# A change to a kernel

A Trainium2 kernel in raw Bass. Each change is traced through the code before it is run; then its result is given, and at the end why.

## The inputs

The reference program's inputs, by name, type and shape:

~~~text
L0_attn_x: float32 [4, 1024, 256]
L0_attn_miu_x: float32 [1, 1, 256]
L0_attn_lam: float32 [5, 1, 1, 256]
L0_attn_A: float32 [256, 160]
L0_attn_Bp: float32 [5, 32, 256]
L0_attn_td_miu: float32 [1, 1, 256]
L0_attn_tdA: float32 [256, 64]
L0_attn_tdB: float32 [64, 256]
L0_attn_u: float32 [4, 64]
L0_attn_Wk: float32 [256, 256]
L0_attn_Wv: float32 [256, 256]
L0_attn_Wr: float32 [256, 256]
L0_attn_Wo: float32 [256, 256]
L0_attn_Wg1: float32 [256, 160]
L0_attn_Wg2: float32 [160, 256]
L0_attn_gamma: float32 [256]
L0_attn_beta: float32 [256]
L0_ffn_Wr: float32 [256, 8]
L0_ffn_br: float32 [8]
L0_ffn_W1: float32 [8, 256, 512]
L0_ffn_b1: float32 [8, 512]
L0_ffn_W2: float32 [8, 512, 256]
L0_ffn_b2: float32 [8, 256]
~~~

## The kernel

This version passes the check below. Parts that the changes do not touch are left out, as marked.

~~~python
from contextlib import ExitStack
import numpy as np
import concourse.bass as bass
from concourse import mybir
F32 = mybir.dt.float32
F32R = mybir.dt.float32r
I32 = mybir.dt.int32
U32 = mybir.dt.uint32
ALU = mybir.AluOpType
ACT = mybir.ActivationFunctionType
AX = mybir.AxisListType
P = 128
NB, T, C = 4, 1024, 256
TOK = NB * T
CC = C // P
HEAD = 64
H2 = P // HEAD
NT = TOK // P
NCH = T // P
HID, E = 512, 8
HC = HID // P
LORA, NS = 32, 5
# ... lines 23 to 29 left out
UB = NB // 2
UN = UB * P
# ... lines 32 to 51 stand in the diff
NLEV = len(LEVELS)
NPAIR = NLEV + 1
LSTEP = 512 // (CC * UB)
NGROW = 7
NJ = 2 * NB
TC5 = NS * P
CSN, CRN = 64, 64
def seq(u, c):
    return 2 * c + u
# ... lines 61 to 67 stand in the diff
            return ctx.enter_context(nc.sbuf_tensor(name, shape, dt))
        xnT = sb("xnT", [P, CC, NB, T + 1])
        w1 = sb("w1", [P, E * CC * HID])
        w2 = sb("w2", [P, E * HC * C])
        b1c = sb("b1c", [P, E * HC])
        bst = sb("bst", [P, NS, C], F32R)
# ... lines 74 to 80 left out
        con = sb("con", [P, NCONST])
        msk = sb("msk", [P, len(LEVELS), LEAF], U32)
        brr = sb("brr", [P, E])
        S = sb("S", [P, 2, UB * CC, P])
# ... lines 85 to 91 left out
        spare = sb("spare", [P, FT])
        of_row = sb("of_row", [P, FT, 2])
# ... lines 94 to 96 left out
        cd = sb("cd", [P, 2, NS, UN])
        mix = sb("mix", [P, 3, CC, UB, P])
        ba = sb("ba", [P, CC, UB, P])
# ... lines 100 to 102 left out
        V = sb("V", [P, 2, UB, C])
        tg = sb("tg", [P, 2, UN + UB * QT])
        tw = sb("tw", [UB * TDR, P])
        AT = sb("AT", [P, 2, H2, CC, UB, P])
        AP_ = sb("AP_", [P, H2, CC, UB, LEAF])
        Ku = sb("Ku", [P, CC, UB, P])
        sq = sb("sq", [P, UB, C])
        yn = sb("yn", [P, UB, C])
        z = sb("z", [P, UB, C])
        Kt, zT = yn, sq
        res = sb("res", [P, 2, UB, C])
        xs = sb("xs", [P, 2, C])
        xsT = sb("xsT", [P, CC, P])
        w1s = sb("w1s", [P, CC, HC, P])
        hsT = sb("hsT", [P, HC, P])
        ys = sb("ys", [P, 2, C])
        b2t = sb("b2t", [P, 2, C])
        gn2 = sb("gn2", [P, 2, UB * GROUPS])
        gv, gy = (gn2[:, n, :] for n in range(2))
        G2 = ctx.enter_context(nc.psum_tensor("G2", [P, 1024], F32))
        F2 = ctx.enter_context(nc.psum_tensor("F2", [P, 1024], F32))
        YB = ctx.enter_context(nc.psum_tensor("YB", [P, 1024], F32))
        G = [G2[:, 0:512], G2[:, 512:1024]]
        FA, FB = F2[:, 0:512], F2[:, 512:1024]
        LL = ctx.enter_context(nc.psum_tensor("LL", [P, 1024], F32))
        L = [LL[:, 0:512], LL[:, 512:1024]]
# ... lines 129 to 132 left out
        cdh_d = nc.dram_tensor("cdh_d", [LORA, CODES], F32, kind="Internal").ap()
# ... lines 134 to 146 left out
        def flat(a):
            return a.rearrange("p b n -> p (b n)")
# ... lines 149 to 155 left out
        aT = AT[:, 0].rearrange("p h c b n -> p (h c b n)")
        aT1 = AT[:, 1].rearrange("p h c b n -> p (h c b n)")
        rout = aT1[:, 0:NROUTE]
        xall = w1[:, 0:NT * C].rearrange("p (n c) -> p n c", n=NT)
        xxb = [D[:, u, :].rearrange("p (c n) -> p c n", c=CC) for u in range(2)]
        xtok = w2[:, 0:NT * C].rearrange("p (n c) -> p n c", n=NT)
        codes_f = [t[:, :, :, :, :].rearrange("p u c b n -> p (u c b n)")[:, 0:TC5] for t in (R, K)]
        cdf = cd[:, :, :, :].rearrange("p u s n -> p (u s n)")
        codes_h = [cdf[:, 2 * u * TC5:(2 * u + 1) * TC5] for u in range(2)]
        codes_l = [cdf[:, (2 * u + 1) * TC5:(2 * u + 2) * TC5] for u in range(2)]
        lgs = w1s[:, 0, :, :].rearrange("p k n -> p (k n)")[:, 0:NT * E]
        wA = tg[:, 0, 0:CC * GR].rearrange("p (c n) -> p c n", c=CC)
        wrt = w1s[:, 1, 0, 0:CC * E].rearrange("p (c n) -> p c n", c=CC)
        braw = mix[:, :, :, :, :].rearrange("p s c b n -> p (s c b n)")[:, 0:NS * C].rearrange("p (s n) -> p s n", s=NS)
        mhalf = small[:, 59:60]
# ... lines 171 to 181 left out
        def pair_of(j):
            return G if j % 2 == 0 else [FA, FB]
        def kept(d, j, t):
            return d[:, TC5 * (4 * j + t):TC5 * (4 * j + t + 1)]
# ... lines 186 to 200 stand in the diff
            at = 0 if B == 1 else sum(COLS // b for b in (1, 2, 4, 8, 16, 32, 64) if b < B)
# ... lines 202 to 210 stand in the diff
            eng.wait_ge(s["h"], NJ)
            eng.wait_ge(s["hi"], NJ)
            eng.wait_ge(s["lo"], NJ)
            eng.wait_ge(s["ls"], 1)
        def tensor_program(pe):
            def ln_transpose(j):
# ... lines 217 to 220 left out
                elif j > 1:
                    pe.wait_ge(s["sc"], j - 1)
                for cc in range(CC):
                    for t in range(4):
                        i1 = pe.transpose(pair_of(j)[cc][:, P * t:P * (t + 1)], xtok[:, 4 * j + t, cc * P:(cc + 1) * P], ident)
# ... lines 226 to 233 stand in the diff
                        i1 = pe.matmul(L[0][:, n * E:(n + 1) * E], xrow(j, 1)[:, cc, t * P:(t + 1) * P], wrt[:, cc, :], start=(cc == 0), stop=(cc == 1))
# ... lines 235 to 241 stand in the diff
                        for t in range(4):
                            i1 = pe.matmul(YB[LORA * t:LORA * (t + 1), g * P:(g + 1) * P], wA[:, cc, LORA * g:LORA * (g + 1)],
                                           xxb[j % 2][:, cc, t * P:(t + 1) * P], start=(cc == 0), stop=(cc == 1), tile_position=(0, LORA * t))
                i1.then_inc(s["hm"])
# ... lines 246 to 265 stand in the diff
                elif n == 3:
                    pe.wait_ge(s["d"], q + 1)
                else:
                    pe.wait_ge(s["m"], nth(u, c, 3))
# ... lines 270 to 273 left out
            def decay_down(u, c):
                q = seq(u, c)
                pe.wait_ge(s["x"], nth(u, c, 0))
                pe.wait_ge(s["m"], nth(u, c, 0))
# ... lines 278 to 283 left out
            def decay_up(u, c):
# ... lines 285 to 298 left out
            def key(u, c):
                q = seq(u, c)
                pe.wait_ge(s["x"], nth(u, c, 1))
                pe.wait_ge(s["d"], q + 1)
                project(u, c, "k", wk, 1).then_inc(s["km"])
# ... lines 304 to 317 left out
            def gate_down(u, c):
# ... lines 319 to 329 left out
            def level(u, c, li):
# ... lines 331 to 354 left out
            def block(u, c):
# ... lines 356 to 374 left out
            def read_out(u, c, b):
                q = seq(u, c)
                if b == 0:
                    if c == NCH - 1:
                        pe.wait_ge(s["gr"], NGROW * (q + 1))
                    pe.wait_ge(s["spread"], q + 1)
                    pe.wait_ge(s["v"], q + 1)
                    if q > 1:
# ... lines 383 to 388 stand in the diff
                    for h in range(H2):
                        i1 = pe.matmul(Y[:, at + HEAD * h:at + HEAD * (h + 1)], AT[:, u, h, cc, b, :],
                                       V[:, u, b, cc * P + h * HEAD:cc * P + (h + 1) * HEAD], start=False, stop=(h == H2 - 1))
# ... lines 392 to 431 left out
            def tokens(f):
# ... lines 433 to 440 stand in the diff
                    i1 = pe.transpose(FA[:, cc * P:(cc + 1) * P], xs[:, f % 2, cc * P:(cc + 1) * P], ident)
                i1.then_inc(s["fxt"])
                number[f] = pe.value_load(expert[0:1, f:f + 1], min_val=0, max_val=E - 1)
            def hidden(f):
                pe.wait_ge(s["fx"], f + 1)
                if f:
                    pe.wait_ge(s["fy"], f)
                pe.wait_ge(s["fw"], f + 1)
                for k in range(HC):
                    for cc in range(CC):
                        i1 = pe.matmul(FB[:, k * P:(k + 1) * P], w1s[:, cc, k, :], xsT[:, cc, :], start=(cc == 0), stop=(cc == 1))
                i1.then_inc(s["fhm"])
            def down(f):
                pe.wait_ge(s["fh"], f + 1)
                if f == 0:
                    pe.wait_ge(s["ew2"], 128)
                for k in range(HC):
                    i1 = pe.matmul(FB[:, 0:C], hsT[:, k, :], w2[:, bass.ds(number[f] * (HC * C) + k * C, C)], start=(k == 0), stop=(k == HC - 1))
                i1.then_inc(s["fym"])
            def half(h):
                u, c = h % 2, h // 2
                fa, fb, fc = tiles_of(h)
# ... lines 463 to 474 left out
                if fa is not None:
                    down(fa)
                decay_up(u, c + 1)
                level(*v, 1)
# ... lines 479 to 546 stand in the diff
            level(1, c, 0)
            tokens(LAST[0])
            level(1, c, 1)
# ... lines 550 to 576 left out
        def vector_program(dve):
# ... lines 578 to 604 left out
            def low_codes(j):
                dve.wait_ge(s["hi"], j + 1)
                if j > 1:
                    dve.wait_ge(s[f"cl{j % 2}"], CSN * (j // 2))
                dve.tensor_tensor(codes_l[j % 2].bitcast(F32R), codes_f[j % 2], codes_h[j % 2], ALU.subtract).then_inc(s["lo"])
# ... lines 610 to 614 left out
            def weights():
                dve.wait_ge(s["c2"], 80)
                dve.tensor_copy(bst[:, :, :], braw).then_inc(s["step"])
                dve.wait_ge(s["step"], 1)
                at = slice(2 * LORA, 4 * LORA)
                dve.tensor_tensor(bst[at, :, :], braw[at, :, :], bst[at, :, :].bitcast(F32), ALU.subtract).then_inc(s["bst"])
            def centred():
# ... lines 622 to 624 left out
                dve.tensor_reduce(mwv, wv3, AX.X, ALU.add).then_inc(s["step"])
                dve.wait_ge(s["step"], 2)
                dve.tensor_scalar(mwv, mwv, 1.0 / HEAD, None, ALU.mult).then_inc(s["step"])
                dve.wait_ge(s["step"], 3)
                dve.tensor_tensor(wv3, wv3, bcast(mwv, HEAD), ALU.subtract).then_inc(s["wvc"])
            def area(n):
                return flat(res[:, n // 2, :, :])[:, 256 * (n % 2):256 * (n % 2) + 256].rearrange("p (t e) -> p t e", e=E)
            ex, oh, pre, tot = (area(n) for n in range(4))
            Lg = lgs.rearrange("p (t e) -> p t e", e=E)
            m1 = small[:, 0:NT]
            tl, en = small[:, 32:40], small[:, 40:48]
            rank8 = rout[:, RANK8:RANK8 + NT * E].rearrange("p (t e) -> p t e", e=E)
# ... lines 637 to 646 stand in the diff
                dve.wait_ge(s["step"], 7)
                dve.tensor_tensor(ex, ex, bcast(m1, E), ALU.mult).then_inc(s["ve"])
                dve.wait_ge(s["ve"], NJ + 1)
                dve.tensor_reduce(prob[:, :], ex, AX.X, ALU.max).then_inc(s["ve"])
                dve.wait_ge(s["ve"], NJ + 2)
                dve.tensor_tensor(oh, ex, bcast(prob[:, :], E), ALU.is_equal).then_inc(s["ve"])
                dve.wait_ge(s["ve"], NJ + 3)
                dve.wait_ge(s["c2"], 80)
                dve.tensor_tensor(oh, oh, rank8, ALU.mult).then_inc(s["ve"])
                dve.wait_ge(s["ve"], NJ + 4)
                dve.tensor_reduce(m1, oh, AX.X, ALU.max).then_inc(s["ve"])
# ... lines 658 to 666 stand in the diff
            def tiles_of_experts():
                cnt = ex[:, NT - 1, :]
# ... lines 669 to 683 left out
            def places_of_tiles():
# ... lines 685 to 692 left out
                dve.scalar_tensor_tensor(entry[:, :], placef[:, 1, :], float(FT), placef[:, 0, :], ALU.mult, ALU.add).then_inc(s["ent"])
# ... lines 694 to 700 stand in the diff
                tno = rout[0:1, TILE_NO:TILE_NO + FT * (E - 1)].rearrange("p (j e) -> p j e", e=E - 1)
                w2c = flat(res[0:1, 1, :, :])[:, 0:FT * (E - 1)].rearrange("p (j e) -> p j e", e=E - 1)
                ef = small[0:1, 0:FT]
                dve.wait_ge(s["slot"], 1)
# ... lines 705 to 725 stand in the diff
                else:
                    dve.wait_ge(s["km"], q + 1)
                bk = bank(u, c, f"m{n}")
# ... lines 729 to 735 stand in the diff
                buf = mixture(u, c, n)
                dve.tensor_tensor(buf, buf, xunit(u, c, 1), ALU.add).then_inc(s["x"])
            def key(u, c):
                q = seq(u, c)
                dve.wait_ge(s["km"], q + 1)
                dve.wait_ge(s["d"], q + 1)
                if q > 1:
                    dve.wait_ge(s["kT"], q - 1)
                dve.scalar_tensor_tensor(flat4(K[:, u]), D[:, u, 0:COLS], 1.0, bank(u, c, "k")[:, :], ALU.min, ALU.mult).then_inc(s["k"])
            def level(u, c, li):
# ... lines 746 to 778 left out
            def levels(u, c, *of):
                for li in of:
                    level(u, c, li)
                    if li:
                        grow(u, c, LEVELS[li], li - 1)
# ... lines 784 to 826 left out
            def expert_out(f):
                dve.wait_ge(s["fym"], f + 1)
                dve.wait_ge(s["bp"], f + 1)
                if f > 1:
                    dve.wait_ge(s[f"ys{f % 2}"], 16 * (f // 2))
                dve.scalar_tensor_tensor(ys[:, f % 2, :], FB[:, 0:C], of_row[:, f, 1:2], b2t[:, f % 2, :], ALU.mult, ALU.add).then_inc(s["fy"])
            def half(h):
                u, c = h % 2, h // 2
                fa, fb, fc = tiles_of(h)
# ... lines 836 to 840 left out
                levels(*v, 0)
                mixed(u, c + 1, 2)
                if fa is not None:
# ... lines 844 to 851 stand in the diff
                add_state(u, c)
                mixed(u, c + 1, 3)
                added(u, c + 1, 3)
                variance(u, c)
                levels(*v, 3)
# ... lines 857 to 870 stand in the diff
            moments(0)
            for j in range(NJ):
# ... lines 873 to 877 left out
                if j > 1:
                    low_codes(j - 2)
                if j == 2:
                    weights()
                elif j == 4:
# ... lines 883 to 926 stand in the diff
            c = NCH - 1
            levels(1, c, 0)
            levels(1, c, 1)
# ... lines 930 to 947 left out
        def scalar_program(act):
# ... lines 949 to 954 left out
            def columns(j):
# ... lines 956 to 963 left out
                i1.then_inc(s["sc"])
            def codes(j):
                act.wait_ge(s["hm"], j + 1)
                if j > 1:
                    act.wait_ge(s["lo"], j - 1)
                act.activation(codes_f[j % 2].rearrange("p (t g) -> p t g", g=NS), YB[:, 0:TC5].rearrange("p (g t) -> p t g", g=NS), ACT.Tanh).then_inc(s["h"])
                act.wait_ge(s["h"], j + 1)
# ... lines 971 to 976 stand in the diff
                act.activation(ex, ex, ACT.Exp).then_inc(s["exp"])
            def decay_down(u, c):
                q = seq(u, c)
                act.wait_ge(s["tA"], q + 1)
                if q:
                    act.wait_ge(s["tB"], q)
                act.activation(tw[:, :], bank(u, c, "tw")[:, 0:P], ACT.Tanh).then_inc(s["tw"])
            def decay(u, c):
# ... lines 985 to 1004 left out
            def gate_down(u, c):
                q = seq(u, c)
                act.wait_ge(s["gm"], q + 1)
                if q > 1:
                    act.wait_ge(s["gg"], q - 1)
                act.activation(tg[:, u, :], bank(u, c, "tg")[:, 0:UN + UB * QT], ACT.Tanh).then_inc(s["tg"])
            def bonus(u, c):
# ... lines 1012 to 1019 left out
            def block(u, c):
                q = seq(u, c)
                act.wait_ge(s["lev"], NPAIR * (q + 1))
                if q > 1:
                    act.wait_ge(s["y"], q - 1)
                act.activation(AT[0:LEAF, u, :, :, :, LEAF:P].rearrange("p h c b n -> p (h c b) n"), pairs[0:LEAF, :, 0:LEAF], ACT.Copy).then_inc(s["big"])
            def spread(u, c):
                act.wait_ge(s["a"], NLEV * (seq(u, c) + 1))
                for k in range(P // LEAF):
                    at = slice(LEAF * k, LEAF * (k + 1))
                    i1 = act.activation(AT[at, u, :, :, :, at].rearrange("p h c b n -> p (h c b) n"),
                                        AP_[at, :, :, :, :].rearrange("p h c b n -> p (h c b) n"), ACT.Copy)
                i1.then_inc(s["spread"])
            def key_back(u, c):
                q = seq(u, c)
# ... lines 1035 to 1042 stand in the diff
                act.wait_ge(s["y"], q + 1)
                if q:
                    act.wait_ge(s["om"], q)
                act.activation(flat(sq), Y[:, :], ACT.Square).then_inc(s["sq"])
            def gated_back(u, c):
                act.wait_ge(s["zt"], seq(u, c) + 1)
                act.activation(flat(zT), Y[:, :], ACT.Copy).then_inc(s["zc"])
# ... lines 1050 to 1055 left out
            def last_bias(f):
                act.wait_ge(s[f"b2{f % 2}"], 16 * (f // 2 + 1))
                if f == 0:
                    act.wait_ge(s["back"], 16)
                act.activation(b2t[:, f % 2, :], b2t[:, f % 2, :], ACT.Copy, scale=of_row[:, f, 1:2]).then_inc(s["bp"])
            number = {}
            def tokens(f):
                act.wait_ge(s["fxt"], f + 1)
                if f:
                    act.wait_ge(s["fhm"], f)
                act.activation(xsT[:, :, :].rearrange("p c n -> p (c n)"), FA[:, 0:C], ACT.Copy).then_inc(s["fx"])
                number[f] = act.value_load(expert[0:1, f:f + 1], min_val=0, max_val=E - 1)
            def weights(f):
                if f:
                    act.wait_ge(s["fhm"], f)
                else:
                    act.wait_ge(s["ew1"], 144)
                    act.wait_ge(s["ex"], 1)
                n = act.value_load(expert[0:1, f:f + 1], min_val=0, max_val=E - 1)
                act.activation(w1s[:, :, :, :].rearrange("p c k n -> p (c k n)"), w1[:, bass.ds(n * (CC * HID), CC * HID)], ACT.Copy).then_inc(s["fw"])
            def rectified(f):
                act.wait_ge(s["fhm"], f + 1)
                if f:
                    act.wait_ge(s["fym"], f)
                for k in range(HC):
                    i1 = act.activation(hsT[:, k, :], FB[:, k * P:(k + 1) * P], ACT.Relu, bias=b1c[:, bass.ds(number[f] * HC + k, 1)])
                i1.then_inc(s["fh"])
            def half(h):
                u, c = h % 2, h // 2
                fa, fb, fc = tiles_of(h)
# ... lines 1086 to 1091 left out
                if fa is not None:
                    rectified(fa)
# ... lines 1094 to 1112 stand in the diff
                spread(*v)
                out(u, c)
            act.dma_start(vec[:, :], io["vec"]).then_inc(s["cv"], 16)
            act.dma_start(con[:, :], io["con"]).then_inc(s["cn"], 16)
            for dst, src in ((wrt, io["Wr"].rearrange("(c p) n -> p c n", p=P)),
                             (wA, io["A"].rearrange("(c p) n -> p c n", p=P)), (brr[:, :], io["br"].partition_broadcast(P))):
                act.dma_start(dst, src).then_inc(s["c1"], 16)
            act.wait_ge(s["z_pool"], 1)
            act.activation(small[:, 60:61], mhalf, ACT.Identity)
            act.wait_ge(s["omx"], 1)
            for j in range(NJ + 2):
                if j < NJ:
                    normalise(j)
                if j > 1:
                    codes(j - 2)
                if j < NJ:
                    columns(j)
            j = NJ - 1
            act.wait_ge(s["hi"], NJ)
            for t in range(4):
                act.dma_start(kept(cdh_d, j, t), codes_h[j % 2][LORA * t:LORA * (t + 1), :]).then_inc(s[f"ch{j % 2}"], 16)
# ... lines 1134 to 1157 stand in the diff
            tokens(LAST[0])
            last_bias(LAST[0])
# ... lines 1160 to 1180 left out
        def gpsimd_program(pool):
            def inverse_deviation(j):
                rs = moments_of(j)[2]
# ... lines 1184 to 1190 stand in the diff
                pool.tensor_tensor(gy, gv, mhalf[:, 0:1].broadcast_to([P, UB * GROUPS]), ALU.pow).then_inc(s["gy"])
            def tokens(f):
                if f == 0:
                    pool.wait_ge(s["srow"], 1)
# ... lines 1195 to 1202 stand in the diff
                pool.wait_ge(s[landed[-1][0]], landed[-1][1])
                landed.append((name, count))
            def expert_rows(f):
                if f == 0:
                    pool.wait_ge(s["drow"], 2)
                pool.wait_ge(s["fy"], f + 1)
                after_last_sum(f"ys{f % 2}", 16 * (f // 2 + 1))
                pool.indirect_dma_start(io["out"], bass.IndirectOffsetOnAxis(dst_row[:, f:f + 1], 0), ys[:, f % 2, :], None,
                                        compute_op=ALU.add).then_inc(s[f"ys{f % 2}"], 16)
            def attention_rows(u, c):
                pool.wait_ge(s["o"], seq(u, c) + 1)
                after_last_sum(f"st{u}", 16 * (c + 1))
                pool.dma_start(ores[c, u, :, :, :], res[:, u, :, :], accum_op=ALU.add).then_inc(s[f"st{u}"], 16)
            def half(h):
                u, c = h % 2, h // 2
                fa, fb, fc = tiles_of(h)
                if fa is not None:
                    tokens(fa + 2)
                if h:
# ... lines 1222 to 1234 stand in the diff
            pool.wait_ge(s["z_pool"], 2)
            pool.memset(S[:, :, :, :], 0.0)
            pool.memset(AP_[:, :, :, :, :], 0.0).then_inc(s["z_pool"])
# ... lines 1238 to 1255 stand in the diff
            tokens(LAST[2])
# ... lines 1257 to 1266 left out
        def sync_program(sp):
            def load(j):
                sp.dma_start(xall[:, 4 * j:4 * j + 4, :], xdr[j, :, :, :]).then_inc(s[f"x{j}"], 16)
            def keep_codes(j):
                if j < NJ - 1:
                    sp.wait_ge(s["hi"], j + 1)
                    for t in range(4):
                        sp.dma_start(kept(cdh_d, j, t), codes_h[j % 2][LORA * t:LORA * (t + 1), :]).then_inc(s[f"ch{j % 2}"], 16)
                sp.wait_ge(s["lo"], j + 1)
                for t in range(4):
                    sp.dma_start(kept(cdl_d, j, t), codes_l[j % 2][LORA * t:LORA * (t + 1), :]).then_inc(s[f"cl{j % 2}"], 16)
            def codes(u, c):
                q = seq(u, c)
                if c:
                    sp.wait_ge(s["mm"], nth(u, c - 1, 4))
                for k in range(4):
                    src = (cdl_d if k % 2 else cdh_d).rearrange("r (s b t) -> r s b t", s=NS, b=NB)
                    sp.dma_start(cd[LORA * k:LORA * (k + 1), u, :, :].rearrange("r s (b n) -> r s b n", b=UB),
                                 src[:, :, UB * u:UB * (u + 1), c * P:(c + 1) * P]).then_inc(s[f"cr{u}"], 16)
            def bias(f):
                if f > 1:
                    sp.wait_ge(s["fy"], f - 1)
                e = sp.value_load(expert[0:1, f:f + 1], min_val=0, max_val=E - 1)
                sp.dma_start(b2t[:, f % 2, :], io["b2"][bass.ds(e * C, C)].partition_broadcast(P)).then_inc(s[f"b2{f % 2}"], 16)
# ... lines 1291 to 1302 left out
            for dst, src in (
# ... lines 1304 to 1312 left out
                sp.dma_start(dst, src).then_inc(s["w"], 16)
            sp.wait_ge(s["z_pool"], 2)
            sp.dma_start(xn_d[0:1, :], hsT[0:1, 0:CC, :]).then_inc(s["xk"], 16)
            sp.dma_start(tile_d.rearrange("(p f) o -> p (f o)", f=FT), hsT[:, 0:1, 0:2 * FT]).then_inc(s["tz"], 16)
            for j in range(NJ):
                sp.wait_ge(s["xna"], j + 1)
# ... lines 1319 to 1338 stand in the diff
            for k in range(NCH):
                at = slice(NB * P * k, NB * P * (k + 1))
                sp.dma_start(io["out"][at, :], io["x"][at, :]).then_inc(s["out"], 16)
            sp.dma_start(io["out"][TOK:TOK + P, :], io["x"][0:P, :]).then_inc(s["out"], 16)
# ... lines 1343 to 1346 left out
            sp.wait_ge(s["out"], 16 * (NCH + 1))
            sp.wait_ge(s["st0"], 16 * NCH)
            sp.wait_ge(s["st1"], 16 * NCH)
# ... lines 1350 to 1356 left out
def constants():
    con = np.zeros((P, NCONST), np.float32)
    con[:, IDN:IDN + P] = np.eye(P)
    a = np.arange(P)
    rout = np.zeros((P, NROUTE), np.float32)
    con[:, TRI:TRI + P] = a[:, None] < a[None]
    con[:, ONE:ONE + P] = 1
    rout[:, RANK8:RANK8 + NT * E] = np.tile(E - np.arange(E), NT)
# ... lines 1365 to 1372 stand in the diff
        at = (s == t) if B == 0 else (s // (2 * B) == t // (2 * B)) & (s % (2 * B) < B) & (t % (2 * B) >= B)
        msk[:, n, 0:LEAF if B == 0 else LEAF // 2] = at if B == 0 else at.reshape(P, -1, 2, B)[:, :, 1].reshape(P, LEAF // 2)
    return con, rout, msk
def kernel(**inp):
# ... lines 1377 to 1379 left out
    con, rout, msk = constants()
# ... lines 1381 to 1392 left out
    io = {k: nc.dram_tensor(f"in_{k}", v.shape, mybir.dt.from_np(v.dtype), kind="ExternalInput").ap()
          for k, v in arrays.items()}
    io["out"] = nc.dram_tensor("out", (TOK + P, C), F32, kind="ExternalOutput").ap()
# ... lines 1396 to 1398 left out
~~~

## The check

Each version is built for the chip and then run in the instruction-level simulator with its race detector on. The run must end, and the outputs must be finite and agree with the reference within bounds. A version can fail by a data race, a semaphore race, a deadlock, NaN or inf, wrong values, a read of memory that it has not written, or a refusal by the build. The simulator fills memory that was never written with NaN and refuses most reads of bytes that still belong to an earlier tile. The race detector takes semaphore waits and drains, with what follows from them, as order. Queue order serves between TensorE's matmuls and transposes, except in the row-tile case below; on another engine it does not order a compute instruction's write after an earlier compute instruction's read, whatever the distance. It also counts as data races, when nothing orders them, two engines on one PSUM bank and 32-partition quadrant, reads included; two matmuls from different row tiles of one tiling mode into one bank and quadrant; and two Pool instructions in which different Q7 cores both read or both write the same 16 partitions, the cores being counted from each operand's start partition. A wait on an engine's compute instruction covers its earlier compute instructions. Most reads of SBUF or PSUM bytes last written under another tensor's name are refused, padding included.

## Change 1, to the kernel above

~~~diff
--- before.py
+++ after.py
@@ -32,20 +32,20 @@
 QT = P // 4
 NU = 2 * NCH
 FT = (TOK + E * (P - 1)) // P
-EACH = [2 + h % 2 for h in range(NU - 2)]
+EACH = [0 if h == 0 else 2 if h > 3 and h % 3 == 1 else 3 for h in range(NU - 2)]
 FIRST = [sum(EACH[:h]) for h in range(NU - 1)]
 LAST = list(range(FIRST[-1], FT))
 MX, TDM, UU, LAM = [CC * n for n in range(4)]
 NVEC = LAM + CC * NS
 IDN, TRI, ONE = 0, P, 2 * P
-NCONST = 3 * P
+SPARE = 3 * P
+NCONST = SPARE + 1
 RANK8 = 0
 TILE_AT = RANK8 + E * NT
 TILE_NO = TILE_AT + E * NT
 IOTA = TILE_NO + FT * (E - 1)
 ROW = IOTA + P
-SPARE = ROW + NT
-NROUTE = SPARE + FT
+NROUTE = ROW + NT
 CODES = NS * TOK
 COLS = CC * UN
 CHUNK_TOT = sum(COLS // B for B in (1, 2, 4, 8, 16, 32, 64))
@@ -61,7 +61,7 @@
 def other(u, c):
     return (1, c) if u == 0 else (0, c + 1)
 def nth(u, c, n):
-    return 2 * n + u + 1 if c == 0 else 5 * seq(u, c) + n + 1
+    return 5 * seq(u, c) + n + 1
 def program(nc, io):
     with ExitStack() as ctx:
         def sb(name, shape, dt=F32):
@@ -186,15 +186,9 @@
         def xunit(u, c, shift):
             return xnT[:, :, UB * u:UB * (u + 1), c * P + shift:c * P + shift + P]
         def mixture(u, c, n):
-            if (u, c) == (1, 0):
-                return (yn, z, sq)[n % 3][:, :, :].rearrange("p b n -> p (b n)").rearrange("p (c b n) -> p c b n", c=CC, b=UB)
             return mix[:, n % 3, :, :, :]
         def mixed_in(u, c, n, cc):
             return mixture(u, c, n)[:, cc, :, :].rearrange("p b n -> p (b n)")
-        def steps(u, c):
-            if (u, c) == (1, 0):
-                return xs[:, :, :].rearrange("p t c -> p (t c)").rearrange("p (c b n) -> p c b n", c=CC, b=UB)
-            return ba[:, :, :, :]
         def tiles_of(h):
             return ([None] * 3 + list(range(FIRST[h], FIRST[h] + EACH[h])))[-3:]
         def totals(u, B):
@@ -202,9 +196,9 @@
             return D[:, u, at:at + COLS // B]
         USE = {n: i for i, n in enumerate(("m0", "m1", "tw", "m2", "d", "k", "m3", "v", "m4", "r", "tg"))}
         def bank(u, c, name):
-            return [FA, FB][USE[name] % 2] if (u, c) == (1, 0) else G[(USE[name] + u) % 2]
+            return G[(USE[name] + u) % 2]
         def both(u, c):
-            return (F2 if (u, c) == (1, 0) else G2)[:, :].rearrange("p (b n) -> p b n", b=UB)
+            return G2[:, :].rearrange("p (b n) -> p b n", b=UB)
         def setup_done(eng):
             eng.wait_ge(s["sc"], NJ)
             eng.wait_ge(s["hm"], NJ)
@@ -226,8 +220,6 @@
                 i1.then_inc(s["tr"])
             def ln_logits(j):
                 pe.wait_ge(s["tc"], j + 1)
-                if j == 0:
-                    pe.wait_ge(s["c1"], 48)
                 for t in range(4):
                     n = 4 * j + t
                     for cc in range(CC):
@@ -235,7 +227,9 @@
                 i1.then_inc(s["lg"])
             def ln_codes(j):
                 pe.wait_ge(s["xx"], j + 1)
-                if j:
+                if j == 0:
+                    pe.wait_ge(s["c1"], 48)
+                else:
                     pe.wait_ge(s["h"], j)
                 for g in range(NS):
                     for cc in range(CC):
@@ -246,20 +240,19 @@
             def counts():
                 oh = flat(res[:, 0, :, :])[:, 256:512]
                 pe.wait_ge(s["step"], 8)
-                pe.matmul(FA[:, 0:NT * E], con[:, TRI:TRI + P], oh, start=True, stop=True)
-                pe.matmul(FB[:, 0:NT * E], con[:, ONE:ONE + P], oh, start=True, stop=True).then_inc(s["cnt"])
+                pe.matmul(L[1][:, 0:NT * E], con[:, TRI:TRI + P], oh, start=True, stop=True)
+                pe.matmul(L[1][:, NT * E:2 * NT * E], con[:, ONE:ONE + P], oh, start=True, stop=True).then_inc(s["cnt"])
             def mixed(u, c, n):
                 q = seq(u, c)
                 if n == 0:
                     pe.wait_ge(s[f"cr{u}"], CRN * (c + 1))
-                    if q > 1:
+                    if q:
                         pe.wait_ge(s["r"], q)
-                        if q == 2:
-                            pe.wait_ge(s["tg"], 1)
-                    elif q:
-                        pe.wait_ge(s["step"], 9)
+                    else:
+                        pe.wait_ge(s["bst"], 1)
+                        pe.wait_ge(s["sc"], NJ - 1)
                 elif n == 1:
-                    if q > 1:
+                    if q:
                         pe.wait_ge(s["tg"], q)
                 elif n == 2:
                     pe.wait_ge(s["m"], nth(u, c, 1))
@@ -383,6 +376,8 @@
                         pe.wait_ge(s["S_new"], q - 1)
                     if q:
                         pe.wait_ge(s["zc"], q)
+                    else:
+                        pe.wait_ge(s["z_pool"], 4)
                 for cc in range(CC):
                     at = b * C + cc * P
                     pe.matmul(Y[:, at:at + P], R[:, u, cc, b, :], S[:, u, b * CC + cc, :], start=True, stop=False)
@@ -433,8 +428,6 @@
                 pe.wait_ge(s[f"xs{f % 2}"], 16 * (f // 2 + 1))
                 if f == 0:
                     pe.wait_ge(s["ex"], 1)
-                    pe.wait_ge(s["r"], 2)
-                    pe.wait_ge(s["tg"], 2)
                 else:
                     pe.wait_ge(s["fh"], f)
                 for cc in range(CC):
@@ -479,68 +472,73 @@
                 read_out(u, c, 1)
                 key(u, c + 1)
                 level(*v, 2)
-                tokens(fb)
+                if fb is not None:
+                    tokens(fb)
                 state(u, c)
                 mixed(u, c + 1, 3)
                 value(u, c + 1)
-                hidden(fb)
+                if fb is not None:
+                    hidden(fb)
                 level(*v, 3)
                 mixed(u, c + 1, 4)
                 receptance(u, c + 1)
                 level(*v, 4)
-                down(fb)
-                tokens(fc)
+                if fb is not None:
+                    down(fb)
+                if fc is not None:
+                    tokens(fc)
                 level(*v, 5)
                 gate_up(u, c)
-                hidden(fc)
+                if fc is not None:
+                    hidden(fc)
                 level(*v, 6)
                 gated_back(u, c)
                 gate_down(u, c + 1)
                 block(*v)
                 output(u, c)
-                down(fc)
+                if fc is not None:
+                    down(fc)
             for j in range(NJ + 1):
                 if j < NJ:
                     ln_transpose(j)
                 if j:
+                    ln_codes(j - 1)
                     ln_logits(j - 1)
-                    ln_codes(j - 1)
-            counts()
-            setup_done(pe)
-            pe.wait_ge(s["bst"], 1)
             pe.wait_ge(s["w"], 256)
             mixed(0, 0, 0)
-            mixed(1, 0, 0)
             mixed(0, 0, 1)
-            mixed(1, 0, 1)
+            counts()
             decay_down(0, 0)
-            decay_down(1, 0)
             mixed(0, 0, 2)
             decay_up(0, 0)
-            mixed(1, 0, 2)
             key(0, 0)
-            decay_up(1, 0)
             mixed(0, 0, 3)
-            key(1, 0)
-            mixed(1, 0, 3)
             pe.wait_ge(s["wvc"], 1)
             value(0, 0)
             mixed(0, 0, 4)
             receptance(0, 0)
-            pe.wait_ge(s["z_pool"], 4)
+            setup_done(pe)
+            pe.wait_ge(s["step"], 9)
             level(0, 0, 0)
+            mixed(1, 0, 0)
+            gate_down(0, 0)
+            level(0, 0, 1)
+            mixed(1, 0, 1)
+            level(0, 0, 2)
+            decay_down(1, 0)
+            mixed(1, 0, 2)
+            level(0, 0, 3)
+            decay_up(1, 0)
+            level(0, 0, 4)
+            key(1, 0)
+            mixed(1, 0, 3)
+            level(0, 0, 5)
             value(1, 0)
             mixed(1, 0, 4)
-            level(0, 0, 1)
+            level(0, 0, 6)
             receptance(1, 0)
-            gate_down(0, 0)
-            level(0, 0, 2)
+            block(0, 0)
             gate_down(1, 0)
-            level(0, 0, 3)
-            level(0, 0, 4)
-            level(0, 0, 5)
-            level(0, 0, 6)
-            block(0, 0)
             for h in range(NU - 2):
                 half(h)
             c = NCH - 1
@@ -637,10 +635,11 @@
             def step(n, i1):
                 i1.then_inc(s["step"])
                 dve.wait_ge(s["step"], n)
-            def probabilities():
+            def less_maximum():
                 dve.wait_ge(s["ls"], 1)
                 step(4, dve.tensor_reduce(m1, Lg, AX.X, ALU.max))
                 dve.tensor_tensor(ex, Lg, bcast(m1, E), ALU.subtract).then_inc(s["step"])
+            def probabilities():
                 dve.wait_ge(s["exp"], 1)
                 step(6, dve.tensor_reduce(m1, ex, AX.X, ALU.add))
                 dve.reciprocal(m1, m1).then_inc(s["step"])
@@ -658,9 +657,7 @@
                 dve.wait_ge(s["ve"], NJ + 5)
                 dve.tensor_tensor(oh, rank8, bcast(m1, E), ALU.is_equal).then_inc(s["step"])
             def totals_of_tiles():
-                dve.wait_ge(s["cnt"], 1)
-                dve.tensor_copy(pre, FA[:, 0:NT * E].rearrange("p (t e) -> p t e", e=E))
-                step(9, dve.tensor_copy(tot, FB[:, 0:NT * E].rearrange("p (t e) -> p t e", e=E)))
+                dve.wait_ge(s["step"], 9)
                 for e in range(E):
                     i1 = dve.tensor_tensor_scan(ex[:, :, e], tot[:, :, e], tot[:, :, e], 0.0, ALU.add, ALU.bypass)
                 step(10, i1)
@@ -694,7 +691,7 @@
             def rows_of_tiles():
                 dve.wait_ge(s["back"], 16)
                 dve.tensor_copy(src_row[:, :], of_row[:, :, 0]).then_inc(s["srow"])
-                dve.scalar_tensor_tensor(spare[:, :], of_row[:, :, 0], 0.0, rout[:, SPARE:SPARE + FT], ALU.is_equal, ALU.mult).then_inc(s["drow"])
+                dve.scalar_tensor_tensor(spare[:, :], of_row[:, :, 0], 0.0, con[:, SPARE:SPARE + 1].broadcast_to([P, FT]), ALU.is_equal, ALU.mult).then_inc(s["drow"])
                 dve.wait_ge(s["drow"], 1)
                 dve.scalar_tensor_tensor(dst_row[:, :], of_row[:, :, 0], -1.0, spare[:, :], ALU.add, ALU.add).then_inc(s["drow"])
             def experts_of_tiles():
@@ -705,21 +702,18 @@
                 step(21, dve.tensor_tensor(w2c, tno, en[0:1, 0:E - 1].rearrange("p (o e) -> p o e", o=1).broadcast_to([1, FT, E - 1]), ALU.is_ge))
                 step(22, dve.tensor_reduce(ef, w2c, AX.X, ALU.add))
                 dve.tensor_copy(expert[:, :], ef).then_inc(s["ex"])
-            def difference(u, c):
-                q = seq(u, c)
-                dve.tensor_tensor(steps(u, c), xunit(u, c, 0), xunit(u, c, 1), ALU.subtract).then_inc(s["ba"])
             def mixed(u, c, n):
                 q = seq(u, c)
                 dve.wait_ge(s["mm"], nth(u, c, n))
                 dve.wait_ge(s["ba"], q + 1)
                 if n == 0:
-                    if q > 1:
+                    if q:
                         dve.wait_ge(s["rm"], q)
                 elif n == 1:
-                    if q > 1:
+                    if q:
                         dve.wait_ge(s["gm"], q)
                 elif n == 2:
-                    if q > 1:
+                    if q:
                         dve.wait_ge(s["vm"], q)
                 elif n == 3:
                     dve.wait_ge(s["tA"], q + 1)
@@ -729,7 +723,7 @@
                 for cc in range(CC):
                     i1 = dve.scalar_tensor_tensor(
                         mixed_in(u, c, n, cc), bk[:, cc * UN:(cc + 1) * UN], cvec(LAM + CC * n, cc),
-                        steps(u, c)[:, cc, :, :].rearrange("p b n -> p (b n)"), ALU.add, ALU.mult)
+                        ba[:, cc, :, :].rearrange("p b n -> p (b n)"), ALU.add, ALU.mult)
                 i1.then_inc(s["m"])
             def added(u, c, n):
                 dve.wait_ge(s["m"], nth(u, c, n))
@@ -844,8 +838,6 @@
                     expert_out(fa)
                 added(u, c + 1, 2)
                 levels(*v, 1)
-                if h == 0:
-                    rows_of_tiles()
                 key(u, c + 1)
                 decay_state(u, c)
                 levels(*v, 2)
@@ -857,14 +849,18 @@
                 normed(u, c)
                 mixed(u, c + 1, 4)
                 levels(*v, 4)
-                expert_out(fb)
+                if fb is not None:
+                    expert_out(fb)
+                if h == 0:
+                    rows_of_tiles()
                 affine(u, c)
                 levels(*v, 5)
                 added(u, c + 1, 4)
                 gated(u, c)
                 levels(*v, 6)
                 grow(*v, 64, 6)
-                expert_out(fc)
+                if fc is not None:
+                    expert_out(fc)
             dve.wait_ge(s["z_pool"], 1)
             dve.wait_ge(s["cv"], 16)
             dve.tensor_scalar(omx, vec[:, MX:MX + CC], -1.0, 1.0, ALU.mult, ALU.add).then_inc(s["omx"])
@@ -883,44 +879,47 @@
                     centred()
             shifted(NJ - 1)
             low_codes(NJ - 2)
+            low_codes(NJ - 1)
             logits()
-            low_codes(NJ - 1)
+            less_maximum()
             probabilities()
-            difference(0, 0)
+            setup_done(dve)
+            mixed(0, 0, 0)
+            added(0, 0, 0)
+            mixed(0, 0, 1)
+            added(0, 0, 1)
             totals_of_tiles()
+            mixed(0, 0, 2)
+            added(0, 0, 2)
             tiles_of_experts()
+            key(0, 0)
+            mixed(0, 0, 3)
+            added(0, 0, 3)
             places()
             slots()
             places_of_tiles()
-            setup_done(dve)
-            mixed(0, 0, 0)
-            added(0, 0, 0)
-            difference(1, 0)
+            mixed(0, 0, 4)
+            added(0, 0, 4)
+            dve.wait_ge(s["z_pool"], 3)
+            levels(0, 0, 0)
+            levels(0, 0, 1)
             mixed(1, 0, 0)
             added(1, 0, 0)
-            mixed(0, 0, 1)
-            added(0, 0, 1)
+            levels(0, 0, 2)
             mixed(1, 0, 1)
             added(1, 0, 1)
-            mixed(0, 0, 2)
-            added(0, 0, 2)
-            key(0, 0)
+            levels(0, 0, 3)
             mixed(1, 0, 2)
             added(1, 0, 2)
-            mixed(0, 0, 3)
-            added(0, 0, 3)
+            levels(0, 0, 4)
+            experts_of_tiles()
             key(1, 0)
-            experts_of_tiles()
             mixed(1, 0, 3)
             added(1, 0, 3)
-            dve.wait_ge(s["z_pool"], 4)
-            levels(0, 0, 0)
-            mixed(0, 0, 4)
-            added(0, 0, 4)
-            levels(0, 0, 1)
+            levels(0, 0, 5)
             mixed(1, 0, 4)
             added(1, 0, 4)
-            levels(0, 0, 2, 3, 4, 5, 6)
+            levels(0, 0, 6)
             grow(0, 0, 64, 6)
             for h in range(NU - 2):
                 half(h)
@@ -971,6 +970,11 @@
                 if j > 1:
                     act.wait_ge(s[f"ch{j % 2}"], CSN * (j // 2))
                 act.activation(codes_h[j % 2].bitcast(F32R), codes_f[j % 2], ACT.Copy).then_inc(s["hi"])
+            def counted():
+                act.wait_ge(s["cnt"], 1)
+                for n in range(2):
+                    i1 = act.activation(flat(res[:, 1, :, :])[:, 256 * n:256 * (n + 1)], L[1][:, 256 * n:256 * (n + 1)], ACT.Copy)
+                i1.then_inc(s["step"])
             def exponentials():
                 ex = flat(res[:, 0, :, :])[:, 0:256]
                 act.wait_ge(s["step"], 5)
@@ -1035,8 +1039,6 @@
                 act.wait_ge(s["kT"], q + 1)
                 if q:
                     act.wait_ge(s["z"], q)
-                else:
-                    act.wait_ge(s["gm"], 2)
                 act.activation(flat(Kt), BB[:, :], ACT.Copy).then_inc(s["kt"])
             def squares(u, c):
                 q = seq(u, c)
@@ -1094,19 +1096,26 @@
                     weights(fa + 1)
                 decay(u, c + 1)
                 squares(u, c)
-                tokens(fb)
-                last_bias(fb)
+                if fb is not None:
+                    tokens(fb)
+                    last_bias(fb)
                 value(u, c + 1)
-                rectified(fb)
-                weights(fb + 1)
+                if fb is not None:
+                    rectified(fb)
+                    weights(fb + 1)
+                if h == 0:
+                    weights(0)
                 receptance(u, c + 1)
-                tokens(fc)
-                last_bias(fc)
+                if fc is not None:
+                    tokens(fc)
+                    last_bias(fc)
                 bonus(u, c + 1)
-                rectified(fc)
+                if fc is not None:
+                    rectified(fc)
                 gated_back(u, c)
                 gate_down(u, c + 1)
-                weights(fc + 1)
+                if fc is not None:
+                    weights(fc + 1)
                 if v == (1, 0):
                     act.wait_ge(s["z_pool"], 5)
                 block(*v)
@@ -1134,24 +1143,23 @@
             setup_done(act)
             exponentials()
             act.wait_ge(s["w"], 256)
+            counted()
             decay_down(0, 0)
-            decay_down(1, 0)
             decay(0, 0)
-            decay(1, 0)
             bonus(0, 0)
             act.wait_ge(s["bst"], 1)
             value(0, 0)
             receptance(0, 0)
+            gate_down(0, 0)
+            decay_down(1, 0)
+            decay(1, 0)
             value(1, 0)
             receptance(1, 0)
-            gate_down(0, 0)
+            bonus(1, 0)
+            act.wait_ge(s["z_pool"], 4)
+            block(0, 0)
+            spread(0, 0)
             gate_down(1, 0)
-            block(0, 0)
-            act.wait_ge(s["z_pool"], 4)
-            spread(0, 0)
-            act.wait_ge(s["ex"], 1)
-            bonus(1, 0)
-            weights(0)
             for h in range(NU - 2):
                 half(h)
             c = NCH - 1
@@ -1184,7 +1192,13 @@
                 pool.wait_ge(s["ve"], j + 1)
                 pool.tensor_tensor(rs, rs, mhalf[:, 0:1].broadcast_to([P, 4]), ALU.pow).then_inc(s["rs"])
             def difference(u, c):
-                pool.wait_ge(s["m"], nth(u, c, 0) - 1)
+                q = seq(u, c)
+                if q:
+                    pool.wait_ge(s["m"], 5 * q)
+                if q < 2:
+                    pool.wait_ge(s["tc"], 4 * u + 3)
+                elif c == NCH // 2:
+                    pool.wait_ge(s["tc"], NJ)
                 pool.tensor_tensor(ba[:, :, :, :], xunit(u, c, 0), xunit(u, c, 1), ALU.subtract).then_inc(s["ba"])
             def deviation(u, c):
                 pool.wait_ge(s["gv"], seq(u, c) + 1)
@@ -1195,8 +1209,6 @@
                     pool.wait_ge(s["xk"], 16 * (NJ + 1))
                 if f > 1:
                     pool.wait_ge(s["fxt"], f - 1)
-                else:
-                    pool.wait_ge(s["m"], nth(1, 0, 4))
                 pool.indirect_dma_start(xs[:, f % 2, :], None, xn_d, bass.IndirectOffsetOnAxis(src_row[:, f:f + 1], 0)).then_inc(s[f"xs{f % 2}"], 16)
             landed = [("out", 16 * (NCH + 1))]
             def after_last_sum(name, count):
@@ -1222,13 +1234,20 @@
                     attention_rows((h - 1) % 2, (h - 1) // 2)
                 if fa is not None:
                     expert_rows(fa)
-                tokens(fb + 2)
+                if fb is not None:
+                    tokens(fb + 2)
                 deviation(u, c)
-                expert_rows(fb)
-                tokens(fc + 2)
+                if h == 0:
+                    tokens(0)
+                    tokens(1)
+                if fb is not None:
+                    expert_rows(fb)
+                if fc is not None:
+                    tokens(fc + 2)
                 if c + 1 + u < NCH:
                     difference(1 - u, c + 1 + u)
-                expert_rows(fc)
+                if fc is not None:
+                    expert_rows(fc)
             pool.memset(mhalf, -0.5)
             pool.memset(xnT[:, :, :, 0:1], 0.0).then_inc(s["z_pool"])
             pool.memset(hsT[:, :, :], 0.0).then_inc(s["z_pool"])
@@ -1238,18 +1257,19 @@
             pool.memset(aT, 0.0).then_inc(s["z_pool"])
             for j in range(NJ):
                 inverse_deviation(j)
+                if j == 6:
+                    difference(0, 0)
+            difference(1, 0)
             pool.wait_ge(s["ent"], 2)
             pool.wait_ge(s["tz"], 16)
             for t in range(NT):
                 pool.indirect_dma_start(tile_d, bass.IndirectOffsetOnAxis(entry[:, t:t + 1], 0), kept_of[:, t, :], None).then_inc(s["kept"], 16)
-            difference(0, 1)
+                if t == 18:
+                    difference(0, 1)
             pool.wait_ge(s["kept"], 16 * NT)
             pool.dma_start(of_row[:, :, :], tile_d.rearrange("(p f) o -> p f o", f=FT)).then_inc(s["back"], 16)
             pool.wait_ge(s["ex"], 1)
-            pool.wait_ge(s["drow"], 1)
             pool.memset(aT1, 0.0).then_inc(s["z_pool"])
-            tokens(0)
-            tokens(1)
             for h in range(NU - 2):
                 half(h)
             c = NCH - 1
@@ -1319,20 +1339,22 @@
                 sp.wait_ge(s["xnd"], j + 1)
                 sp.dma_start(xkr[j, :, :, :], xtok[:, 4 * j:4 * j + 4, :]).then_inc(s["xk"], 16)
                 keep_codes(j)
-            for u in range(2):
-                sp.wait_ge(s[f"ch{u}"], CSN * NB)
-                sp.wait_ge(s[f"cl{u}"], CSN * NB)
-            codes(0, 0)
-            codes(1, 0)
+                if j > 5:
+                    u = j - 6
+                    sp.wait_ge(s["ch0"], CSN * NB)
+                    sp.wait_ge(s["cl0"], CSN * NB)
+                    sp.wait_ge(s["ch1"], CSN * (3 + u))
+                    sp.wait_ge(s["cl1"], CSN * (3 + u))
+                    codes(u, 0)
             sp.dma_start(b1c[:, :], io["b1c"]).then_inc(s["ew1"], 16)
+            for e in range(E):
+                sp.dma_start(w1[:, e * CC * HID:(e + 1) * CC * HID].rearrange("p (c n) -> p c n", c=CC),
+                             io["W1"][e].rearrange("(c p) n -> p c n", p=P)).then_inc(s["ew1"], 16)
             sp.wait_ge(s["xk"], 16 * (NJ + 1))
             sp.wait_ge(s["tr"], NJ)
             for e in range(E):
                 sp.dma_start(w2[:, e * HC * C:(e + 1) * HC * C].rearrange("p (c n) -> p c n", c=HC),
                              io["W2"][e].rearrange("(c p) n -> p c n", p=P)).then_inc(s["ew2"], 16)
-            for e in range(E):
-                sp.dma_start(w1[:, e * CC * HID:(e + 1) * CC * HID].rearrange("p (c n) -> p c n", c=CC),
-                             io["W1"][e].rearrange("(c p) n -> p c n", p=P)).then_inc(s["ew1"], 16)
             codes(0, 1)
             sp.wait_ge(s["ex"], 1)
             bias(0)
@@ -1365,8 +1387,8 @@
     rout[:, TILE_AT:TILE_AT + E * NT] = np.tile(P * np.arange(NT), E)
     rout[:, TILE_NO:IOTA] = np.repeat(np.arange(FT), E - 1)
     rout[:, IOTA:ROW] = a
-    rout[:, ROW:SPARE] = 1 + P * np.arange(NT) + a[:, None]
-    rout[:, SPARE:] = 1 + TOK + a[:, None]
+    rout[:, ROW:] = 1 + P * np.arange(NT) + a[:, None]
+    con[:, SPARE] = 1 + TOK + a
     msk = np.zeros((P, len(LEVELS), LEAF), np.uint32)
     s, t = (a % LEAF)[:, None], np.arange(LEAF)[None]
     for n, B in enumerate(LEVELS):
~~~

### Trace

1. Hunks in order.
 - `EACH` starts with 0. `SPARE` moves from `rout` to `con`. `nth` becomes uniform.
 - The (1,0) aliases of `mixture`, `steps`, `bank` and `both` go, so unit (1,0) uses `mix`, `ba` and `G`.
 - PE: logits and codes swap, `counts` uses `L[1]`, `mixed` waits change, a `z_pool` wait moves into `read_out`, experts become optional, and the prologue is reordered.
 - DVE: `less_maximum` is split off, pre/tot copies leave, `difference` leaves, `rows_of_tiles` moves, and the prologue is reordered.
 - ACT: `counted` is added, the gm wait is dropped, `weights(0)` moves into half 0, and the prologue is reordered.
 - Pool: `difference` takes all units, and `tokens(0)`/`tokens(1)` move into half 0.
 - SP: `codes(u,0)` move into the loop, and the w1 load goes ahead of w2.

2. Tile counts. FT = 5112 // 128 = 39. `EACH` over h=0..13 is one 0, four 2s (h=4,7,10,13) and nine 3s, which is 35, the same total as 7*5. `LAST` is 35..38. Half 13 ends at fc=34 and issues `tokens(36)`; `tokens(LAST[2])` then issues 37. For a count of 2, fa is None and fb, fc carry both tiles. Tokens 0 and 1 come from h=0, and every f adds f+2. No tile is skipped or repeated.

3. Constants. `NROUTE` = 785+128+32 = 945, within the 1024 of `aT1`. `con` is 385 wide and its column 384 holds 1+TOK+a. An empty place gives 0-1+1+TOK+a = TOK+a, as before. The operand is a broadcast [P,1] SBUF column, legal as a tensor input. PE needs `ident` from the same DMA, and DVE reaches `rows_of_tiles` only through PE results, so the load is ordered.

4. Counters. With `nth` = 5q+n+1, mm, m and x must finish 1..5 for (0,0) and 6..10 for (1,0). PE and DVE issue all five of (0,0) before the first of (1,0). This agrees.

5. Does early `codes(0,0)` read codes not yet stored? Codes are stored at token*5+g, while the read is s*4096+b*1024+t. The largest position for u=0 is 16384+1024+127 = 17535, token 3507, block j=6. The waits are ch0, cl0 >= 256 (j=0,2,4,6) and ch1, cl1 >= 192 (j=1,3,5), so everything through 6 has landed. For u=1 the maximum is 19583, token 3916, j=7, and the waits are 256. Enough.

6. Does that load overwrite live `codes_h`/`codes_l`? `cd[:,0]` is columns 0:1280, exactly parity 0. Its last use is j=6: the DMA out is complete and `lo` >= 7 has been awaited. Parity 1 is loaded after `lo` 8 and ch1 256. Can ch1's 192 be met by j=7 increments? ACT waits ch1 >= 192 before writing `codes_h[1]` for j=7, so those come later. No semaphore race.

7. The w1 load overwrites `xall`. SP has waited `xna` and `xnd` >= 8, the completions of the normalised rows; xkr reads `xtok`, not `xall`. `ew1` still totals 16+128 = 144. The moments lines are left out, but each normalisation needs its moments. The w2 load keeps its xk and tr waits.

8. `mixed(0,0,0)` writes G[0] with `sc` >= 7. Even j uses G, the last being j=6, which gives sc=7; transposes of j=7 are in F2. `mixed(0,0,1)` uses G[1], covered likewise. `bst` is awaited. `braw` overlays `mix`, and DVE's first write waits mm, which follows PE's wait on bst, so that write after read is ordered.

9. `counts` writes the L[1] halves 0:256 and 256:512. Both are single start=True matmuls, so cleared bits do no harm. ACT reads after `cnt`, and DVE reads L[0], another bank. The step values are 4, 5, 6, 7, 8 on DVE, then 9 from ACT; DVE waits 9 before step 10, and only m, x come between. PE waits 9 and `ls` before `level(0,0,0)`. `counted` fills res[1] 0:512, which is `pre` and `tot`.

10. Is there a cycle around `counts`? PE needs cr0, bst and w, then step 8. DVE reaches step 8 through exp; ACT's exp needs `lo` 8, and `low_codes(7)` now precedes `logits()`. That needs hi 8, hm 8 and xx 8, the first two from the loops and xx 8 from `shifted(NJ - 1)` right after DVE's loop. Nothing in this chain waits on SP's w1 load. No cycle.

11. `ba` has one buffer. `difference(0,0)` waits tc >= 3: batches 0 and 1 start in j=0 and 2. (1,0) waits m >= 5 and tc >= 7: j=4 and 6. (0,1) waits m >= 10, inside the t=18 scatter. Can DVE reach m=10 without the remaining scatters? `experts_of_tiles` waits `slot`, and `back` is first awaited in half 0, so yes. At c=4, tc NJ covers odd blocks; c=3 ends at xnT index 512, token 511, still in the even block. Pool's `z_pool` wait covers column 0.

12. G for (1,0): m0 is in G[1], last holding r, and waits r >= 1. m1 is in G[0], last holding tg, and waits tg >= 1. ACT runs receptance(0,0), gate_down(0,0), decay_down(1,0), in agreement. `mix` buffers: n=0 waits rm, n=1 waits gm, n=2 waits vm, the previous users of buffers 0, 1, 2.

13. Interleaving: DVE does levels 0, 1, mixed(1,0,0), level 2, mixed 1, level 3, mixed 2, level 4, key, mixed 3, level 5, mixed 4, level 6. PE's gate_down(0,0) precedes DVE's gm need. PE's mixed(1,0,2) waits m 7, produced after level 2, already issued. decay_up(1,0) needs tw from x 6, produced earlier. key needs d 2 before level 5. Each need points backwards. Bodies of `level`, `grow` and `bonus` are left out, but half(h) uses a similar order.

14. Zeroing: DVE waits z_pool 3 for `AP_`, ACT waits 4 before block and spread, and PE waits 4 at the first read_out. `aT1` is cleared after ex, the last `rout` read; dropping the drow wait is matched by moving SPARE to `con`. The block for (1,0) waits z_pool 5.

15. Dropped guards: gm >= 2 in `key_back` protected yn as a mixture; r, tg >= 2 and the m wait protected F2 and xs. All those aliases are gone. `rows_of_tiles` waits back; Pool gives gy before blocking in `tokens(0)` on srow, so half 0 proceeds. ACT's `weights(0)` waits ex and ew1, and lgs and wrt are dead by then.

16. Nothing found fails. The riskiest new access is `codes(0,0)` reading DRAM and overwriting `cd[:,0]` during setup, closed by `sp.wait_ge(s["ch1"], CSN * (3 + u))` and its three companions. Residual risk lies in left-out level and bonus waits. The forecast is a pass.

Verdict before the run: it passes the check (chance of passing: 80 in 100).

### Result

The version passed the check. It also gave the right result on a Trainium2 chip.

## Why change 1 passed

A near version failed with a data race:

~~~text
RaceCondition: Single-core race (core 0)
READ(cdh_d) without proper synchronization with prior op WRITE(cdh_d) that updates s_ch1 to 80, but this READ only waited on s_ch1 >= 64. Both are SDMA packets (numbered per (queue, engine) ring, over the whole run, in the order their producers registered them): prior is packets on HWDGE queue of SP (qSPDynamicHW) engines 0,1,2,3,4,5,6,7,8,9,10,11,12,13,14,15 (#59 on engine 0); current is packets on HWDGE queue of SP (qSPDynamicHW) engines 0,1,2,3,4,5,6,7,8,9,10,11,12,13,14,15 (#67 on engine 0): same ring (engine 0), but no packet from #59 up to (not including) #67 carries DMB, and a bit on th [cut]
[cut]
~~~

From that version to this one (the hunks that bear on the fault; 9 others are left out):

~~~diff
--- before.py
+++ after.py
@@ -1308,7 +1300,4 @@
                 if c:
                     sp.wait_ge(s["mm"], nth(u, c - 1, 4))
-                if c == NCH // 2:
-                    sp.wait_ge(s["ch1"], CSN * NB)
-                    sp.wait_ge(s["cl1"], CSN * NB)
                 for k in range(4):
                     src = (cdl_d if k % 2 else cdh_d).rearrange("r (s b t) -> r s b t", s=NS, b=NB)
@@ -1351,8 +1340,10 @@
                 sp.dma_start(xkr[j, :, :, :], xtok[:, 4 * j:4 * j + 4, :]).then_inc(s["xk"], 16)
                 keep_codes(j)
-                if j in (3, 7):
-                    u = j // 4
-                    sp.wait_ge(s["ch0"], CSN * (j // 2 + 1))
-                    sp.wait_ge(s["cl0"], CSN * (j // 2 + 1))
+                if j > 5:
+                    u = j - 6
+                    sp.wait_ge(s["ch0"], CSN * NB)
+                    sp.wait_ge(s["cl0"], CSN * NB)
+                    sp.wait_ge(s["ch1"], CSN * (3 + u))
+                    sp.wait_ge(s["cl1"], CSN * (3 + u))
                     codes(u, 0)
             sp.dma_start(b1c[:, :], io["b1c"]).then_inc(s["ew1"], 16)
~~~

The easiest break is `codes(0, 0)` inside SP's setup loop. Stores are laid out as token*5+g, but the load takes `"r (s b t)"`, so it does not follow batch order. For u=0 its furthest position is 4*4096 + 1024 + 127 = 17535, which is token 3507, stored at j=6. The four waits on ch0, cl0 (256) and ch1, cl1 (`CSN * (3 + u)` = 192) cover j=0 to 6. At u=1 all four are 256.

The near version loaded u=0 at `if j in (3, 7)`, waiting only for `ch0` and `cl0` at 128. The message gives a read of `cdh_d` that knew only s_ch1 >= 64, against the write that raises it to 80. That write is the first store of j=3, t=0, columns 7680 to 8319. The load's s=2, b=0 run is 8192 to 8319, so they overlap. The 64 likely came from ACT's wait before it rewrote `codes_h[1]`, passed on through `hi`.

The deciding rule is the Trainium skill's: on one engine or queue a later DMA's read is not ordered after an earlier DMA's write, and a dependent read needs the first DMA's full semaphore count. The message agrees: same ring, no barrier. The chip run of the passing version gave the right result; no chip run of the near version is shown.

The trace in hindsight. The forecast was right. Step 5 decided it: it derived positions 17535 and 19583, blocks j=6 and j=7, and matched them to waits of 256 and 192. The near version's message confirms that, at j=3 with `ch0` awaited only to 128, j=3's store was not covered. Step 6 closed the overwrite of `cd` and the question whether j=7 increments could meet 192: ACT waits for ch1 at 192 before it writes the codes that are stored next. Steps 7, 12 and 13 rested partly on left-out lines: the moments, the projections behind rm, gm and vm, and the bodies of `level`, `grow` and `bonus`. The pass settles those doubts for the simulator's check, and the chip run gave the right result.

To carry over. When a DRAM load is moved into the loop that stores its source, map the load's furthest index through both layouts to a store iteration, and check a full-count wait on every semaphore, of either parity, that covers the stores up to it.
